# A change to a kernel

A Trainium2 kernel in raw Bass. Each change is traced through the code before it is run; then its result is given, and at the end why.

## The inputs

From the reference program:

~~~python
kernel_name = 'mk_seq_preln_d1_jaxref_r4_102af7'
~~~

The reference program's inputs, by name, type and shape:

~~~text
L0_attn_x: float32 [8, 512, 256]
L0_attn_qkv_w: float32 [768, 256]
L0_attn_out_w: float32 [256, 256]
L0_ffn_w1_w: float32 [1024, 256]
L0_ffn_w1_s: float32 [1024]
L0_ffn_w2_w: float32 [1024, 256]
L0_ffn_w2_s: float32 [1024]
L0_ffn_h1_w: float32 [1024, 1024]
L0_ffn_h1_s: float32 [1024]
L0_ffn_h2_w: float32 [1024, 1024]
L0_ffn_h2_s: float32 [1024]
L0_ffn_w3_w: float32 [256, 1024]
L0_ffn_w3_s: float32 [256]
~~~

## The kernel

This version passes the check below. Parts that the changes do not touch are left out, as marked.

~~~python
import concourse.bass as bass
from concourse import mybir
from contextlib import ExitStack
F32 = mybir.dt.float32
F32R = mybir.dt.float32r
U16 = mybir.dt.uint16
I32 = mybir.dt.int32
ALU = mybir.AluOpType
ACT = mybir.ActivationFunctionType
AX = mybir.AxisListType
P = 128
NB, SEQ, EMB = 8, 512, 256
HEADS, HD = 16, 16
HID = 1024
NT = SEQ // P
NF = EMB // P
NH = HID // P
# ... lines 18 to 23 left out
UNITS = NT * HEADS // UH
# ... lines 25 to 29 left out
SM_RING = 3
STAT_RING = 4
# ... lines 32 to 39 stand in the diff
DEEP = 2 * NH
HALF = SEQ // 2
STEPS = UNITS + NT
SLOTS, SLOT = NH, HID
H1_AT, H2_AT, DN_AT, UP_AT = 0, NH, 2 * NH, 2 * NH + 2
CHUNKS = UP_AT + 4
DN_SLOTS, UP_SLOTS = (0, 1), (2, 3, 4, 5)
FIRST = {0: H1_AT, 1: H1_AT + 1, 2: UP_AT, 3: UP_AT + 1, 4: UP_AT + 2, 5: UP_AT + 3, 6: H1_AT + 6, 7: H1_AT + 7}
OTHERS = [n for n in range(CHUNKS) if n not in FIRST.values()]
CHECKS = (SLOTS + 6) // 2
# ... lines 50 to 61 left out
def layer_kernel(nc, x, qkvT, outT, ffn_w, ffn_s, s3row, rope, mask, small, out):
    x_v = x.rearrange("b (t p) e -> b p t e", p=P)
    out_v = out.rearrange("b (t p) e -> b t p e", p=P)
    qk_scratch = [[nc.dram_tensor(f"qk_scratch{c % 2}{f}", (2, PAIRS // NF, P, SEQ), F32, kind="Internal").ap()
                   for f in range(NF)] for c in range(2)]
    w_scratch = nc.dram_tensor("w_scratch", (P, CHUNKS * SLOT), F32, kind="Internal").ap()
    W_UP, W_H1 = 0, 2 * NF * HID
    W_H2 = W_H1 + NH * HID
    W_DN = W_H2 + NH * HID
    def chunk_of_weights(n):
        if n < DN_AT:
            layer, m = divmod(n, NH)
            at = (W_H1, W_H2)[layer]
            return ffn_w[:, at:at + NH * HID].rearrange("p (k o) -> p k o", o=HID)[:, :, m * P:(m + 1) * P]
        if n < UP_AT:
            at = W_DN + (n - DN_AT) * SLOT
            return ffn_w[:, at:at + SLOT].rearrange("p (k o) -> p k o", o=P)
        m = 2 * (n - UP_AT)
        return ffn_w[:, W_UP:W_H1].rearrange("p (u o) -> p u o", o=HID)[:, :, m * P:(m + 2) * P]
    ctx = ExitStack()
    with ctx:
        def sem(name):
            return ctx.enter_context(nc.semaphore(name))
# ... lines 85 to 88 left out
        def sb(name, shape, dt=F32, at=None):
            size = 4
            for n in shape[1:]:
                size *= n
            if at is None:
                at = used[0]
                used[0] = (at + size + 31) // 32 * 32
                assert used[0] <= base + arena_bytes, (name, used[0] - base, arena_bytes)
            return nc.alloc_sbuf_tensor_at(name, shape, dt, offset=at)
        W = sb("W", [P, SLOTS, SLOT], F32R)
        a_at = used[0]
        a_hi = sb("a_hi", [P, NH, SEQ], F32R)
        a_lo = sb("a_lo", [P, NH, SEQ], F32R)
        b_at = used[0]
        b_hi = sb("b_hi", [P, NH, SEQ], F32R)
        b_lo = sb("b_lo", [P, NH, SEQ], F32R)
        a_sum = sb("a_sum", [P, NH, SEQ], at=a_at)
        a_act = sb("a_act", [P, NH, SEQ], at=a_at + NH * SEQ * 4)
        b_sum = sb("b_sum", [P, NH, SEQ], at=b_at)
        b_act = sb("b_act", [P, NH, SEQ], at=b_at + NH * SEQ * 4)
        x2_hi = sb("x2_hi", [P, NF, SEQ], F32R, at=b_at)
        x2_lo = sb("x2_lo", [P, NF, SEQ], F32R, at=b_at + NF * SEQ * 4)
        silu = sb("silu", [P, 4, HALF], at=b_at + 2 * NF * SEQ * 4)
        stage_a = sb("stage_a", [P, SLOTS, SLOT], at=a_at)
        stage_b = sb("stage_b", [P, 6, SLOT], at=b_at + 2 * NF * SEQ * 4)
        Ks = sb("Ks", [P, PAIRS, SEQ], F32R)
# ... lines 115 to 119 left out
        x_in = sb("x_in", [P, NT, EMB])
        rot = sb("rot", [P, 2, SEQ], at=x_at)
        x1 = sb("x1", [P, NT, EMB])
# ... lines 123 to 129 stand in the diff
        k_at = used[0]
        k = sb("k", [P, NF, SEQ])
        xn2 = sb("xn2", [P, NT, EMB], at=k_at)
        v_even = sb("v_even", [P, NT, EMB])
        v_odd = sb("v_odd", [P, NT, EMB])
        split = sb("split", [P, 4, SEQ], F32R)
        split_first = sb("split_first", [P, 4, SEQ], F32R, at=pt_at)
        inv_sum = sb("inv_sum", [P, EMB])
        rinv_wide = sb("rinv_wide", [P, HEADS, HD])
        Vg = sb("Vg", [HEADS * NGLOB, EMB])
# ... lines 140 to 158 left out
        low_sum = sb("low_sum", [P, CHECKS + 1])
        low_all = sb("low_all", [P, 1])
        exact_int = sb("exact_int", [1, 1], I32)
        qkv_w = sb("qkv_w", [P, NF, 3 * EMB])
        out_w = sb("out_w", [P, NF, EMB])
        scales = sb("scales", [P, 4, NH])
        s3 = sb("s3", [P, EMB])
        cos_sin = sb("cos_sin", [P, 2, SEQ])
# ... lines 167 to 169 left out
        at = 0
        ident = consts[:, at:at + P]
        at += P
        headmask = consts[:, at:at + HPT]
        at += HPT
        minus_half = consts[:, at:at + 1]
        at += 1
        assert at + UH * NGLOB + 4 * UH == small.shape[1]
# ... lines 178 to 183 left out
        def v_bank(b, t):
            if b == 1:
                return bank[t // 2][:, t % 2 * EMB:(t % 2 + 1) * EMB]
            return bank[4 + t % 2][:, 0:EMB]
        def parts_of(b, f):
            return split_first if (b, f) == (0, 1) else split
        consts_loaded = sem("consts_loaded")
# ... lines 191 to 196 stand in the diff
        h1_staged = [sem(f"h1_staged{n}") for n in range(2)]
        up_staged = sem("up_staged")
        dn_staged = sem("dn_staged")
        h2_staged = [sem(f"h2_staged{n}") for n in range(NH // 2)]
        w_placed = sem("w_placed")
        late_seen = sem("late_seen")
# ... lines 203 to 206 left out
        split_saved = [[sem(f"split_saved{f}{kind}") for kind in "qk"] for f in range(NF)]
# ... lines 208 to 211 left out
        low_summed = sem("low_summed")
# ... lines 213 to 269 left out
        mul_done = sem("mul_done")
# ... lines 271 to 275 left out
        deep_split = sem("deep_split")
        down_done = sem("down_done")
# ... lines 278 to 284 stand in the diff
            return r + 2 < NB
        def tile_at(n, lag):
# ... lines 287 to 289 left out
        def _(sp):
            def save_split(b, f, kind):
                sp.wait_ge(split_done, 2 * NF * b + 2 * f + kind + 1)
                if b >= 2:
                    if kind:
# ... lines 295 to 304 stand in the diff
                used = UNITS * b + GROUPS * (t - 1) + GROUPS // NF * (f + 1)
                wait(sp, s_done, 2 * used)
                pairs = slice(f * PAIRS // NF, (f + 1) * PAIRS // NF)
                for half in range(2):
                    rows = slice(half * PARTS * HD, (half + 1) * PARTS * HD)
                    sp.dma_start(Qs[rows, pairs, half, :].bitcast(F32),
                                 qk_scratch[b % 2][f][0].rearrange("s p c -> p s c")[rows, :, t * P:(t + 1) * P])\
                        .then_inc(q_stacked[f], 16)
            def load_keys(b, f):
                sp.wait_ge(split_saved[f][1], 16 * SAVES * (b + 1))
                wait(sp, s_done, HALVES * b)
                sp.dma_start(Ks[:, f * PAIRS // NF:(f + 1) * PAIRS // NF, :].bitcast(F32),
                             qk_scratch[b % 2][f][1].rearrange("s p c -> p s c")).then_inc(k_stacked[f], 16)
            def load_first_stacks(b):
                for f in range(NF):
                    load_queries(b, 0, f)
                    load_keys(b, f)
            def save_weights(n):
                src = chunk_of_weights(n)
                sp.dma_start(w_scratch[:, n * SLOT:(n + 1) * SLOT].rearrange("p (k o) -> p k o", o=src.shape[2]), src)\
                    .then_inc(scratch_written[n], 16)
            def load_weights(n, slot):
                sp.wait_ge(scratch_written[n], 16)
                sp.dma_start(W[:, slot, :].bitcast(F32), w_scratch[:, n * SLOT:(n + 1) * SLOT])\
                    .then_inc(w_loaded[slot], 16)
            def load_x(b):
                wait(sp, rope_done, 2 * NF * b)
                sp.dma_start(x_in[:, :, :], x_v[b]).then_inc(x_loaded, 16)
            def load_x1(b):
                if b:
                    sp.wait_ge(y_copied, 16 * b)
                    sp.wait_ge(xn2_done, NT * b)
                sp.dma_start(x1[:, :, :], x_v[b]).then_inc(x1_loaded, 16)
            def store_y(b):
                for t in range(NT):
                    sp.wait_ge(y_done, NT * b + t + 1)
                    sp.dma_start(out_v[b, t], y_acc[:, t, :]).then_inc(y_stored, 16)
            def copy_x1(b):
                if b:
                    sp.wait_ge(y_stored, 16 * NT * b)
                else:
                    sp.wait_ge(low_summed, CHECKS + 1)
                sp.wait_ge(x1_added, NT * (b + 1))
                sp.dma_start(y_acc[:, :, :], x1[:, :, :]).then_inc(y_copied, 16)
            def beside_attention(r):
                deep = max(r, 0) * DEEP
                shift = 0 if r >= 0 else SHIFT
                for n in range(UNITS):
                    if has_a(r) and n % 2 and n < LATER:
                        load_queries(r + 1, n // GROUPS + 1, n % GROUPS // 2)
                    if r >= 0:
                        sp.wait_ge(deep_done, deep + n + 1)
                        if n < NH:
                            load_weights(H2_AT + n, n)
                        elif n - NH in DN_SLOTS:
                            load_weights(DN_AT + n - NH, n - NH)
                        elif r + 1 < NB:
                            if n - NH in UP_SLOTS:
                                load_weights(UP_AT + UP_SLOTS.index(n - NH), n - NH)
                            else:
                                load_weights(H1_AT + n - NH, n - NH)
                    if r == 0 and 4 <= n < 4 + SLOTS:
                        save_weights(FIRST[n - 4])
                    if r >= 0 and has_q(r):
                        if n in (4, 5, 6, 7):
                            save_split(r + 2, (n - 4) // 2, n % 2)
                        if n == 8 and r + 3 < NB:
                            load_x(r + 3)
# ... lines 373 to 378 stand in the diff
                            save_weights(OTHERS[2 * n - 28])
                            save_weights(OTHERS[2 * n - 27])
                if has_q(r):
                    load_first_stacks(r + 2)
            sp.dma_start(x_in[:, :, :], x_v[0]).then_inc(x_loaded, 16)
            sp.dma_start(consts[:, :], small).then_inc(consts_loaded, 16)
            sp.dma_start(qkv_w[:, :, :], qkvT).then_inc(qkv_loaded, 16)
            sp.dma_start(cos_sin[:, :, :], rope).then_inc(rope_loaded, 16)
# ... lines 387 to 403 stand in the diff
            for r in range(NB):
                if r:
                    sp.wait_ge(down_done, NT * r)
# ... lines 407 to 410 left out
                if r + 1 < NB:
                    load_x1(r + 1)
                sp.wait_ge(gated_done, GATED * (r + 1))
                for slot in UP_SLOTS:
                    load_weights(H1_AT + slot, slot)
                beside_attention(r)
            store_y(NB - 1)
            sp.wait_ge(y_stored, 16 * NT * NB)
        @block.tensor
        def _(pe):
# ... lines 421 to 449 left out
            def qk_projection(r, n):
                b, f, kind = r + 2, n // 2, n % 2
# ... lines 452 to 455 left out
                col = kind * EMB + f * P
# ... lines 457 to 470 left out
            def v_projection(r, tiles=range(NT)):
                b = r + 2
                for t in tiles:
# ... lines 474 to 476 left out
                    elif t < 2:
# ... lines 478 to 480 left out
                    for kk in range(NF):
                        mm = nc.tensor.matmul(v_bank(b, t), xnT[:, kk, t * P:(t + 1) * P],
                                              qkv_w[:, kk, 2 * EMB:3 * EMB], start=(kk == 0), stop=(kk == NF - 1))
                    mm.then_inc(v_done, 1)
            def values_of_first(r):
# ... lines 486 to 488 left out
                for kk in range(NF):
                    mm = nc.tensor.matmul(MISC[0:HEADS * NGLOB, 0:EMB],
                                          xnG[:, kk, :, :].rearrange("p h j -> p (h j)"),
                                          qkv_w[:, kk, 2 * EMB:3 * EMB], start=(kk == 0), stop=(kk == NF - 1))
                mm.then_inc(vg_done, 1)
            def scores(a, n):
# ... lines 495 to 499 left out
                if a == 0 and n == 0:
                    pe.wait_ge(q_zeroed, 2)
# ... lines 502 to 508 stand in the diff
                for half in range(2):
                    for c2 in range(2):
# ... lines 511 to 537 left out
            def weighted_values(a, n):
                i, g = n // GROUPS, n % GROUPS
                f = g * UH // HPT
                pe.wait_ge(cur_kept, UNITS * a + n + 1)
                if i:
                    pe.wait_ge(prev_kept, LATER * a + n - GROUPS + 1)
                if g == 0:
                    wait(pe, pv_kept, NT * a + i)
                out = bank[7][:, f * P:(f + 1) * P]
                v = (v_even, v_odd)[g % 2]
                for side in ((1, 0) if i else (1,)):
                    for c in range(UH):
                        col = f * P + 32 * c
                        mm = nc.tensor.matmul(out[32 * c:32 * c + 32, :], v[:, i - 1 + side, col:col + 32],
                                              PT[:, n % 2, side, c, :], start=(g == 0 and side == 1),
                                              stop=(g == GROUPS - 1 and side == (0 if i else 1) and i < 2),
                                              skip_group_check=True)
                if g == GROUPS - 1:
                    if i > 1:
                        pe.wait_ge(vg_kept, a + 1)
                        pe.wait_ge(glob_kept, 2 * a + i - 1)
                        for f in range(NF):
                            mm = nc.tensor.matmul(bank[7][:, f * P:(f + 1) * P], Vg[:, f * P:(f + 1) * P], PgT[:, :],
                                                  start=False, stop=(f == NF - 1), skip_group_check=True)
                    pe.wait_ge(rinv_spread, NT * a + i + 1)
                    for f in range(NF):
                        mm = nc.tensor.transpose(
                            bank[7][:, EMB + f * P:EMB + (f + 1) * P],
                            rinv_wide[:, f * HPT:(f + 1) * HPT, :].rearrange("p h d -> p (h d)"), ident)
                mm.then_inc(pv_done, 1)
            def out_projection(r, i):
# ... lines 569 to 574 stand in the diff
                mm.then_inc(o_done, 1)
            def ln2_transposes(r, i):
                a = r + 1
                misc_free(r, f"n{i}")
                pe.wait_ge(xn2_done, NT * a + i + 1)
                for f in range(NF):
                    mm = nc.tensor.transpose(MISC[:, f * P:(f + 1) * P], xn2[:, i, f * P:(f + 1) * P], ident)
                mm.then_inc(ln2_turned, 1)
            def gated_tile(r, s, general):
                half, m = s // NH, s % NH
                if s < 4:
                    if r:
                        pe.wait_ge(y_done, NT * (r - 1) + s + 1)
                    elif s == 0:
                        pe.wait_ge(s_free, HALVES)
                    elif s == 2:
                        pe.wait_ge(v_kept, 2 * NT * 2)
                else:
                    pe.wait_ge(mul_done, GATED * r + s - 3)
                if m == 0:
                    pe.wait_ge(x2lo_done, NT * r + NT // 2 * (half + 1))
                slot = UP_SLOTS[m // 2]
                if half == 0 and m % 2 == 0:
                    if r:
                        pe.wait_ge(w_loaded[slot], 16 * 3 * r)
                    elif m == 0:
                        pe.wait_ge(w_placed, SLOTS)
                cols = slice(half * HALF, (half + 1) * HALF)
                for u in range(2):
                    for kk in range(NF):
                        col = ((u * NF + kk) * 2 + m % 2) * P
                        lhsT = W[:, slot, col:col + P]
                        for part, h in enumerate((x2_hi, x2_lo)):
# ... lines 608 to 610 left out
                            mm = nc.tensor.matmul(bank[DOWN_BANKS[s % 4]][:, u * HALF:(u + 1) * HALF],
                                                  lhsT.bitcast(F32) if general else lhsT, rhs,
                                                  start=(kk == 0 and part == 0), stop=(kk == NF - 1 and part == 1))
                mm.then_inc(gated_done, 1)
            def deep_quarter(r, n, quarter, general):
# ... lines 616 to 624 stand in the diff
                    elif m in UP_SLOTS:
                        pe.wait_ge(w_loaded[m], 16 * (3 * r + 1 + layer))
                    else:
                        wait(pe, w_loaded[m], 16 * (2 * r + layer))
                for kk in (2 * quarter, 2 * quarter + 1):
                    if n == 0:
                        pe.wait_ge(up_split, GATED * r + NH + kk + 1)
# ... lines 632 to 634 left out
                    for part, h in enumerate((h_hi, h_lo)):
# ... lines 636 to 638 left out
                        mm = nc.tensor.matmul(bank[n % 2][:, :], lhsT.bitcast(F32) if general else lhsT, rhs,
                                              start=(kk == 0 and part == 0), stop=(kk == NH - 1 and part == 1))
                if quarter == 3:
                    mm.then_inc(deep_done, 1)
            def down_tile(r, t, general):
                if t < 2:
                    if has_a(r):
                        pe.wait_ge(s_free, HALVES * (r + 2))
                    else:
                        pe.wait_ge(mul_done, GATED * (r + 1))
# ... lines 649 to 653 left out
                for kk in range(NH):
                    if t == 0:
                        pe.wait_ge(deep_split, DEEP * r + NH + kk + 1)
                    rhs = W[:, kk // 4, kk % 4 * EMB:(kk % 4 + 1) * EMB]
                    for part, h in enumerate((a_hi, a_lo)):
# ... lines 659 to 661 left out
                        mm = nc.tensor.matmul(bank[DOWN_BANKS[t]][:, 0:EMB], lhsT,
                                              rhs.bitcast(F32) if general else rhs,
                                              start=(kk == 0 and part == 0), stop=(kk == NH - 1 and part == 1))
                mm.then_inc(down_done, 1)
# ... lines 666 to 672 stand in the diff
                    deep_quarter(r, n, 0, general)
                if with_a and 0 <= t < UNITS:
                    turn_cur(a, t)
                if with_f and n < DEEP:
# ... lines 677 to 690 stand in the diff
                    down_tile(r, n - DEEP, general)
                if with_q and nq in LN1_STEPS:
# ... lines 693 to 697 left out
                if with_a:
# ... lines 699 to 702 left out
                    if n in (UNITS + 1, UNITS + 2):
                        ln2_transposes(r, n - UNITS)
            def beside_attention(r, general, first=0):
                for n in range(first, STEPS):
                    step(r, n, general)
                    if r == -1 and n >= UNITS:
                        v_projection(r, [n - UNITS])
                if has_q(r):
                    if r >= 0:
                        v_projection(r)
                    values_of_first(r)
# ... lines 714 to 729 left out
            exact = pe.value_load(exact_int[0:1, 0:1], min_val=0, max_val=1)
            def rounds(general):
# ... lines 732 to 738 stand in the diff
            with pe.If(exact):
                rounds(False)
# ... lines 741 to 743 left out
        def _(act):
# ... lines 745 to 748 left out
            def split_hi(r, n):
                b, f, kind = r + 2, n // 2, n % 2
                act.wait_ge(rope_done, 2 * NF * b + n + 1)
                if (b, f) == (1, 0):
                    act.wait_ge(split_saved[0][kind], 16 * SAVES)
                elif b:
                    act.wait_ge(split_saved[1 - f][kind], 16 * SAVES * (b + f))
                nc.scalar.activation(parts_of(b, f)[:, 2 * kind, :], (q, k)[kind][:, f, :], ACT.Copy,
                                     scale=SPLIT_SCALE[kind]).then_inc(qkhi_done, 1)
            def keep_v(r):
# ... lines 759 to 763 left out
                for t in range(NT):
                    act.wait_ge(v_done, NT * b + (t | 1 if b == 1 else t) + 1)
                    for unit, v in enumerate((v_even, v_odd)):
# ... lines 767 to 791 left out
            def gelu(r, layer, part):
                m0, m1 = GELU_TILES[part]
# ... lines 794 to 797 left out
            def keep_x2hi(a, i):
                act.wait_ge(ln2_turned, NT * a + i + 1)
# ... lines 800 to 818 stand in the diff
                        act.wait_ge(h1_staged[n // 2], 16)
                    elif n == 4:
                        act.wait_ge(up_staged, 16)
                    elif n == 6:
                        act.wait_ge(dn_staged, 16)
                    words = stage_a[:, 2 * n:2 * n + 2, :] if n < SLOTS // 2 else stage_b[:, 2 * n - SLOTS:2 * n - SLOTS + 2, :]
                    words = words.rearrange("p s c -> p (s c)").bitcast(U16)
                    halves = words[:, 0:4 * SLOT:2]
                else:
                    act.wait_ge(late_seen, SLOTS - 1)
                    halves = seen[:, :].bitcast(U16)[:, 0:2 * SLOT:2]
                wait(act, low_summed, n)
                nc.scalar.activation(halves if n == CHECKS else junk[:, :], halves, ACT.Copy,
                                     accum_out=low_sum[:, n:n + 1]).then_inc(low_summed, 1)
            def gated(r):
                def up_hi(s):
                    half, m = s // NH, s % NH
                    cols = slice(half * HALF, (half + 1) * HALF)
                    act.wait_ge(mul_done, GATED * r + s + 1)
                    nc.scalar.copy(a_hi[:, m, cols], a_act[:, m, cols]).then_inc(uphi_done, 1)
                for s in range(GATED):
                    act.wait_ge(gated_done, GATED * r + s + 1)
                    if s >= 4:
                        act.wait_ge(mul_done, GATED * r + s - 3)
                    nc.scalar.activation(silu[:, s % 4, :], bank[DOWN_BANKS[s % 4]][:, 0:HALF], ACT.Silu,
# ... lines 844 to 850 stand in the diff
                a, with_a, with_q, with_f = r + 1, has_a(r), has_q(r), r >= 0
                for n in range(STEPS):
                    nq = n if r >= 0 else n - SHIFT
                    if r == -1:
                        stage_later(n)
                    if with_q and nq - 1 in LN1_STEPS:
                        keep_xnT(r, nq - 1 - LN1_STEPS[0])
                    if with_q and 0 <= nq - QK_STEP - 2 < 2 * NF:
                        split_hi(r, nq - QK_STEP - 2)
                    if with_f and n in (NH, 2 * NH):
                        gelu(r, n // NH - 1, 3)
                    if with_a:
                        if n == 14:
                            keep_globals(a, 0)
                        if n < UNITS:
                            exponentials(a, n)
                        if GROUPS <= n - T_LAG < UNITS:
                            keep_prev(a, n - T_LAG)
                        if n == UNITS:
                            keep_x2hi(a, 0)
                        if n == UNITS + 1:
                            keep_globals(a, 1)
                        if n in (UNITS + 2, UNITS + 3):
                            keep_x2hi(a, n - UNITS - 1)
                    if with_f and n % NH == 4 and n < 2 * NH:
                        gelu(r, n // NH, 0)
                    if with_f and n % NH == 6 and n < 2 * NH:
# ... lines 878 to 885 stand in the diff
                    keep_v(r)
            act.wait_ge(x_loaded, 16)
# ... lines 888 to 893 stand in the diff
            split_hi(-2, 1)
            check_weights(0)
            split_hi(-2, 2)
            check_weights(1)
            split_hi(-2, 3)
# ... lines 899 to 906 stand in the diff
        @block.vector
        def _(dve):
# ... lines 909 to 918 left out
            def rotary(b, n):
                dst = (q, k)[n % 2][:, n // 2, :]
# ... lines 921 to 923 left out
                nc.vector.tensor_tensor(dst, qk_bank(b, n)[:, :], cos_sin[:, 0, :], ALU.mult).then_inc(cos_done, 1)
                nc.vector.stream_shuffle(rot[:, n % 2, :], qk_bank(b, n)[:, :], [p ^ 1 for p in range(32)])\
                    .then_inc(rot_done, 1)
            def split_lo(b, n):
                f, kind = n // 2, n % 2
                dve.wait_ge(qkhi_done, 2 * NF * b + n + 1)
                nc.vector.scalar_tensor_tensor(parts_of(b, f)[:, 2 * kind + 1, :], (q, k)[kind][:, f, :],
                                               SPLIT_SCALE[kind], parts_of(b, f)[:, 2 * kind, :].bitcast(F32), ALU.mult, ALU.subtract)\
                    .then_inc(split_done, 1)
            def global_keys(b):
                dve.wait_ge(rope_done, 2 * NF * (b + 1))
                nc.vector.tensor_tensor(
                    Kg[:, :, :, :], k[:, :, 0:NGLOB].unsqueeze(2).broadcast_to([P, NF, HPT, NGLOB]),
                    headmask.unsqueeze(1).unsqueeze(3).broadcast_to([P, NF, HPT, NGLOB]), ALU.mult).then_inc(kg_done, 1)
# ... lines 938 to 949 left out
            def keep_vg(b):
# ... lines 951 to 953 left out
                nc.vector.tensor_tensor(
                    Vg[:, :].rearrange("p (h d) -> p h d", d=HD),
                    MISC[0:HEADS * NGLOB, 0:EMB].rearrange("p (h d) -> p h d", d=HD),
                    vg_mask[:, :].unsqueeze(2).broadcast_to([HEADS * NGLOB, HEADS, HD]), ALU.mult).then_inc(vg_kept, 1)
            def masked_min(a, n):
# ... lines 959 to 962 left out
                elif n >= SM_RING:
# ... lines 964 to 981 left out
            def keep_cur(a, n):
                dve.wait_ge(cur_turned, UNITS * a + n + 1)
                wait(dve, pv_done, UNITS * a + n - 1)
                if a == 0 and n == 0:
                    for kind in range(2):
                        dve.wait_ge(split_saved[1][kind], 16 * SAVES)
                nc.vector.tensor_copy(PT[:, n % 2, 1, :, :].rearrange("p c q -> p (c q)"), bank[5][:, :])\
                    .then_inc(cur_kept, 1)
            def keep_heads(a, i):
                dve.wait_ge(pv_done, UNITS * a + GROUPS * (i + 1))
                nc.vector.tensor_copy(inv_sum[:, :], bank[7][:, EMB:2 * EMB]).then_inc(inv_done, 1)
                dve.wait_ge(inv_done, NT * a + i + 1)
                nc.vector.tensor_tensor(featT[:, :, i * P:(i + 1) * P],
                                        bank[7][:, 0:EMB].rearrange("p (f q) -> p f q", f=NF),
                                        inv_sum[:, :].rearrange("p (f q) -> p f q", f=NF), ALU.mult)\
                    .then_inc(pv_kept, 1)
            def residual(a, i):
# ... lines 999 to 1001 left out
                nc.vector.tensor_tensor(x1[:, i, :], x1[:, i, :], MISC[:, 0:EMB], ALU.add).then_inc(x1_added, 1)
# ... lines 1003 to 1010 left out
            def keep_x2lo(a, i):
                dve.wait_ge(x2hi_done, NT * a + i + 1)
                nc.vector.tensor_tensor(
                    x2_lo[:, :, i * P:(i + 1) * P], MISC[:, 0:EMB].rearrange("p (f q) -> p f q", f=NF),
                    x2_hi[:, :, i * P:(i + 1) * P].bitcast(F32), ALU.subtract).then_inc(x2lo_done, 1)
            def keep_sum(r, n):
                layer, m = n // NH, n % NH
                dve.wait_ge(deep_done, DEEP * r + n + 1)
                nc.vector.tensor_scalar((b_sum, a_sum)[layer][:, m, :], bank[n % 2][:, :],
                                        scales[:, 2 + layer, m:m + 1], None, ALU.mult).then_inc(sum_kept, 1)
            def finish_y(r, t):
                ps = bank[DOWN_BANKS[t]][:, 0:EMB]
                dve.wait_ge(down_done, NT * r + t + 1)
                nc.vector.tensor_tensor(ps, ps, s3[:, :], ALU.mult).then_inc(down_scaled, 1)
                if t == 0:
                    dve.wait_ge(y_copied, 16 * (r + 1))
                dve.wait_ge(down_scaled, NT * r + t + 1)
# ... lines 1028 to 1041 stand in the diff
                nc.vector.tensor_reduce(low_all[:, :], low_sum[:, :], AX.X, ALU.max).then_inc(low_found, 1)
            def no_low_bits():
                dve.wait_ge(low_added, 1)
                nc.vector.tensor_scalar(exact_int[:, :], bank[0][0:1, 0:1], 0.0, None, ALU.is_ge).then_inc(low_ready, 1)
            def gated(r):
                for s in range(GATED):
                    half, m = s // NH, s % NH
                    if s == 2:
                        ln2_apply(r, NT - 1)
                    dve.wait_ge(silu_done, GATED * r + s + 1)
# ... lines 1052 to 1058 stand in the diff
                for n in range(STEPS):
                    nq = n if r >= 0 else n - SHIFT
# ... lines 1061 to 1068 left out
                    if with_a:
# ... lines 1070 to 1075 left out
                        if 0 <= n - T_LAG < UNITS:
                            keep_cur(a, n - T_LAG)
# ... lines 1078 to 1089 left out
                    if with_q:
# ... lines 1091 to 1097 left out
                            split_lo(b, nq - QK_STEP - 2)
                        if nq == GS_STEP:
# ... lines 1100 to 1107 stand in the diff
                    residual(a, NT - 1)
                if with_f:
# ... lines 1110 to 1125 left out
            split_lo(0, 2 * NF - 1)
            keep_global_scores(0)
# ... lines 1128 to 1135 stand in the diff
        @block.gpsimd
        def _(pool):
# ... lines 1138 to 1145 left out
            def spread_first(b):
                pool.wait_ge(xnT_done, NF * b + 1)
                wait(pool, vg_done, b)
                nc.gpsimd.tensor_copy(xnG[:, :, :, :], xnT[:, :, 0:NGLOB].unsqueeze(2).broadcast_to([P, NF, HEADS, NGLOB]))\
                    .then_inc(xg_done, 1)
            def rotary(b, n):
                dst = (q, k)[n % 2][:, n // 2, :]
# ... lines 1153 to 1157 left out
                nc.gpsimd.tensor_tensor(dst, dst, rot[:, n % 2, :], ALU.add).then_inc(rope_done, 1)
# ... lines 1159 to 1163 left out
            def spread_rinv(a, i):
                pool.wait_ge(rinv_done, NT * a + i + 1)
                wait(pool, pv_done, UNITS * a + GROUPS * i)
                nc.gpsimd.tensor_copy(rinv_wide[:, :, :], rinv[:, :].unsqueeze(2).broadcast_to([P, HEADS, HD]))\
                    .then_inc(rinv_spread, 1)
            def place_global(a, n):
# ... lines 1170 to 1174 left out
                elif a:
# ... lines 1176 to 1194 left out
            def place_weights(slot):
                if slot in UP_SLOTS:
                    pool.wait_ge(up_staged, 16)
                    j = UP_SLOTS.index(slot)
                    src = stage_b[:, 0:4, j * 2 * P:(j + 1) * 2 * P]
                else:
                    for n in range(2):
                        pool.wait_ge(h1_staged[n], 16)
                    src = stage_a[:, :, slot * P:(slot + 1) * P]
                nc.gpsimd.tensor_copy(W[:, slot, :].rearrange("p (k o) -> p k o", o=src.shape[2]), src).then_inc(w_placed, 1)
            def deep_lo(r, layer, part):
                hi, lo, full = ((b_hi, b_lo, b_act), (a_hi, a_lo, a_act))[layer]
                pool.wait_ge(gelu_done, 2 * len(GELU_TILES) * r + len(GELU_TILES) * layer + part + 1)
                for m in range(*GELU_TILES[part]):
                    nc.gpsimd.tensor_tensor(lo[:, m, :], full[:, m, :], hi[:, m, :].bitcast(F32), ALU.subtract)\
                        .then_inc(deep_split, 1)
            def gated(r):
                ln2(r, NT - 1)
                for s in range(GATED):
                    half, m = s // NH, s % NH
                    cols = slice(half * HALF, (half + 1) * HALF)
                    pool.wait_ge(uphi_done, GATED * r + s + 1)
                    nc.gpsimd.tensor_tensor(a_lo[:, m, cols], a_act[:, m, cols], a_hi[:, m, cols].bitcast(F32),
                                            ALU.subtract).then_inc(up_split, 1)
            def beside_attention(r):
# ... lines 1220 to 1227 stand in the diff
                    if with_a:
                        if 2 * GROUPS <= n + 1 < UNITS:
                            place_global(a, n + 1)
                        if (i := tile_at(n, 5)) is not None:
                            spread_rinv(a, i)
                        if n < UNITS + 1 and (i := tile_at(n, 8)) is not None:
                            ln2(a, i)
                            if r >= 0 and i < 2:
                                ln2_apply(a, i)
                        if r == -1 and n in (14, 15):
                            ln2_apply(a, n - 14)
                    if with_q and nq == 0:
                        ln1(b)
                    if with_q and nq == QK_STEP:
                        spread_first(b)
                    if with_q and 0 <= nq - QK_STEP - 1 < 2 * NF:
                        rotary(b, nq - QK_STEP - 1)
                    if with_f and n % NH == 5 and n < 2 * NH:
                        deep_lo(r, n // NH, 0)
                    if with_f and n % NH == 6 and n < 2 * NH:
                        deep_lo(r, n // NH, 1)
                    if with_a and 2 * GROUPS <= n - 1 < UNITS:
                        pack_global(a, n - 1)
                    if with_q and n == UNITS:
                        take_global_scores(b)
            for unit, v in enumerate((v_odd, v_even)):
# ... lines 1254 to 1256 left out
            for half in range(2):
                rows = slice((1 - half) * PARTS * HD, (2 - half) * PARTS * HD)
                wait(pool, q_zeroed, half)
                nc.gpsimd.memset(Qs[rows, :, half, :].bitcast(F32), 0.0).then_inc(q_zeroed, 1)
# ... lines 1261 to 1267 left out
            for slot in range(SLOTS):
                if slot not in UP_SLOTS:
                    place_weights(slot)
            take_global_scores(0)
            beside_attention(-1)
            for r in range(NB):
                gated(r)
                beside_attention(r)
def rope_tables(np):
    inv_freq = (np.float32(1.0) / np.float32(10000.0)
                ** (np.arange(0, HD, 2, dtype=np.float32) / np.float32(HD))).astype(np.float32)
    freqs = np.outer(np.arange(SEQ, dtype=np.float32), inv_freq).astype(np.float32)
# ... lines 1280 to 1284 left out
def masks(np):
    qi, kj = np.arange(P)[:, None], np.arange(P)[None, :]
    before, own = np.where(kj >= qi, 0.0, FAR_OFF), np.where(kj <= qi, 0.0, FAR_OFF)
    before_1 = np.where((kj >= qi) | (kj < NGLOB), 0.0, FAR_OFF)
    window = np.stack([np.concatenate([before, own], 1), np.concatenate([before_1, own], 1)], 1).astype(np.float32)
    rows = np.arange(P)
    headmask = np.where(rows[:, None] // HD == np.arange(HPT)[None, :], -SCALE, 0.0).astype(np.float32)
# ... lines 1292 to 1300 left out
def kernel(**inputs):
# ... lines 1302 to 1310 left out
    qkv = np.concatenate([qkv[:2 * EMB], qkv[2 * EMB:][order]], 0)
    ffn_w = np.concatenate([tiled(given[f"L0_ffn_{n}_w"].T).reshape(P, -1) for n in ("w1", "w2", "h1", "h2", "w3")], 1)
    ffn_s = np.stack([given[f"L0_ffn_{n}_s"].reshape(NH, P).T for n in ("w1", "w2", "h1", "h2")], 1)
    window, small = masks(np)
    arrays = {
        "x": given["L0_attn_x"], "qkvT": tiled(qkv.T), "outT": tiled(given["L0_attn_out_w"].T[order]),
        "ffn_w": ffn_w, "ffn_s": ffn_s, "s3row": given["L0_ffn_w3_s"].reshape(1, EMB),
# ... lines 1318 to 1321 left out
    for name, a in arrays.items():
        feed[f"in_{name}"] = np.ascontiguousarray(a)
        args.append(nc.dram_tensor(f"in_{name}", a.shape, mybir.dt.from_np(a.dtype), kind="ExternalInput").ap())
    args.append(nc.dram_tensor("y", (NB, SEQ, EMB), F32, kind="ExternalOutput").ap())
# ... lines 1326 to 1328 left out
~~~

## The check

Each version is built for the chip and then run in the instruction-level simulator with its race detector on. The run must end, and the outputs must be finite and agree with the reference within bounds. A version can fail by a data race, a semaphore race, a deadlock, NaN or inf, wrong values, a read of memory that it has not written, or a refusal by the build. The simulator fills memory that was never written with NaN and refuses most reads of bytes that still belong to an earlier tile. The race detector takes semaphore waits and drains, with what follows from them, as order. Queue order serves between TensorE's matmuls and transposes, except in the row-tile case below; on another engine it does not order a compute instruction's write after an earlier compute instruction's read, whatever the distance. It also counts as data races, when nothing orders them, two engines on one PSUM bank and 32-partition quadrant, reads included; two matmuls from different row tiles of one tiling mode into one bank and quadrant; and two Pool instructions in which different Q7 cores both read or both write the same 16 partitions, the cores being counted from each operand's start partition. A wait on an engine's compute instruction covers its earlier compute instructions. Most reads of SBUF or PSUM bytes last written under another tensor's name are refused, padding included.

## Change 1, to the kernel above

~~~diff
--- before.py
+++ after.py
@@ -32,8 +32,7 @@
 PARTS = 4
 PAIRS = HEADS // 2
 SPLIT_SCALE = (-SCALE, 1.0)
-Q_PARTS, K_PARTS = (0, 0, 1, 1), (2, 3, 2, 3)
-SAVES = PARTS
+SAVES = 2
 T_LAG, PV_LAG = 2, 3
 HALVES = 2 * UNITS
 GATED = 2 * NH
@@ -123,7 +122,6 @@
         y_at = used[0]
         y_acc = sb("y_acc", [P, NT, EMB])
         junk = sb("junk", [P, 2 * SLOT], U16, at=y_at)
-        seen = sb("seen", [P, SLOT], I32, at=y_at)
         featT = sb("featT", [P, NF, SEQ])
         xnT = sb("xnT", [P, NF, SEQ])
         q = sb("q", [P, NF, SEQ])
@@ -191,6 +189,7 @@
         qkv_loaded = sem("qkv_loaded")
         rope_loaded = sem("rope_loaded")
         msk_loaded = sem("msk_loaded")
+        out_loaded = sem("out_loaded")
         attn_loaded = sem("attn_loaded")
         scratch_written = [sem(f"scratch_written{n}") for n in range(CHUNKS)]
         w_loaded = [sem(f"w_loaded{n}") for n in range(SLOTS)]
@@ -278,7 +277,7 @@
         down_scaled = sem("down_scaled")
         y_done = sem("y_done")
         block = ctx.enter_context(nc.Block())
-        N_CONST = 3
+        N_CONST = 2
         def has_a(r):
             return r + 1 < NB
         def has_q(r):
@@ -295,10 +294,11 @@
                         sp.wait_ge(k_stacked[f], 16 * (b - 1))
                     else:
                         sp.wait_ge(q_stacked[f], 32 * NT * (b - 1))
-                rows = qk_scratch[b % 2][f][kind].rearrange("s (e a d) c -> a s e d c", e=2, a=PARTS)
-                for part, source in enumerate((Q_PARTS, K_PARTS)[kind]):
-                    sp.dma_start(rows[part].rearrange("s e d c -> (s e) d c"),
-                                 parts_of(b, f)[:, source, :].bitcast(F32)).then_inc(split_saved[f][kind], 16)
+                rows = qk_scratch[b % 2][f][kind].rearrange("s (p i j) c -> i j (s p) c", i=2, j=2)
+                for source in range(2):
+                    dst = rows[:, source] if kind else rows[source]
+                    sp.dma_start(dst.rearrange("r p c -> p r c"), parts_of(b, f)[:, 2 * kind + source, :].bitcast(F32)
+                                 .unsqueeze(1).broadcast_to([P, 2, SEQ])).then_inc(split_saved[f][kind], 16)
             def load_queries(b, t, f):
                 if t == 0:
                     sp.wait_ge(split_saved[f][0], 16 * SAVES * (b + 1))
@@ -373,6 +373,12 @@
                     if r == -1:
                         if n in (9, 11, 12, 13):
                             save_split(1, n // 12, int(n in (11, 13)))
+                        if n == 2:
+                            sp.dma_start(out_w[:, :, :], outT).then_inc(out_loaded, 16)
+                            load_x1(0)
+                        if n == 4:
+                            sp.dma_start(scales[:, :, :], ffn_s).then_inc(attn_loaded, 16)
+                            sp.dma_start(s3[:, :], s3row.broadcast_to([P, EMB])).then_inc(attn_loaded, 16)
                         if n == 12:
                             load_x(2)
                         if n >= 14:
@@ -387,17 +393,12 @@
             sp.dma_start(msk[:, :, :], mask).then_inc(msk_loaded, 16)
             for kind in range(2):
                 save_split(0, 0, kind)
-            save_split(0, 1, 0)
-            load_queries(0, 0, 0)
-            load_keys(0, 0)
-            save_split(0, 1, 1)
-            load_queries(0, 0, 1)
-            load_keys(0, 1)
-            sp.dma_start(out_w[:, :, :], outT).then_inc(attn_loaded, 16)
-            sp.dma_start(scales[:, :, :], ffn_s).then_inc(attn_loaded, 16)
-            sp.dma_start(s3[:, :], s3row.broadcast_to([P, EMB])).then_inc(attn_loaded, 16)
+            for kind in range(2):
+                save_split(0, 1, kind)
+            for f in range(NF):
+                load_queries(0, 0, f)
+                load_keys(0, f)
             load_x(1)
-            load_x1(0)
             beside_attention(-1)
             for n in OTHERS[4:]:
                 save_weights(n)
@@ -502,7 +503,7 @@
                 if n:
                     pe.wait_ge(s_free, HALVES * a + 2 * n)
                 elif a:
-                    pe.wait_ge(mul_done, GATED * a)
+                    pe.wait_ge(mul_done, GATED * a - 2)
                 else:
                     pe.wait_ge(rot_done, 2 * NF)
                 lo = 0 if i else P
@@ -569,6 +570,8 @@
                 a = r + 1
                 misc_free(r, f"o{i}")
                 pe.wait_ge(pv_kept, NT * a + i + 1)
+                if a == 0 and i == 0:
+                    pe.wait_ge(out_loaded, 16)
                 for f in range(NF):
                     mm = nc.tensor.matmul(MISC[:, 0:EMB], featT[:, f, i * P:(i + 1) * P], out_w[:, f, :],
                                           start=(f == 0), stop=(f == NF - 1))
@@ -616,9 +619,9 @@
                 layer, m = n // NH, n % NH
                 h_hi, h_lo = ((a_hi, a_lo), (b_hi, b_lo))[layer]
                 if quarter == 0:
-                    if n == 0:
-                        pe.wait_ge(mul_done, GATED * (r + 1))
-                    elif n >= 2:
+                    if n < 2:
+                        pe.wait_ge(mul_done, GATED * (r + 1) - 1 + n)
+                    else:
                         pe.wait_ge(sum_kept, DEEP * r + n - 1)
                     if m in DN_SLOTS:
                         wait(pe, w_loaded[m], 16 * (3 * r + layer))
@@ -666,7 +669,7 @@
             def step(r, n, general):
                 nq = n if r >= 0 else n - SHIFT
                 a, with_a, with_q, with_f = r + 1, has_a(r), has_q(r), r >= 0
-                t, u = n - T_LAG, n - PV_LAG
+                t = n - T_LAG
                 if with_a and n < UNITS:
                     scores(a, n)
                 if with_f and n < DEEP:
@@ -677,14 +680,16 @@
                     deep_quarter(r, n, 1, general)
                 if with_a and 0 <= t < UNITS:
                     turn_prev(a, t)
-                if with_a and n == UNITS:
-                    ln2_transposes(r, 0)
                 if with_a and n == UNITS + 1:
                     turn_globals(r, 1)
                 if with_f and n < DEEP:
                     deep_quarter(r, n, 2, general)
-                if with_a and 0 <= u < UNITS:
-                    weighted_values(a, u)
+                if with_a and n % 2 == 0:
+                    for u in (n - PV_LAG - 1, n - PV_LAG):
+                        if 0 <= u < UNITS:
+                            weighted_values(a, u)
+                if with_a and n == UNITS:
+                    ln2_transposes(r, 0)
                 if with_f and n < DEEP:
                     deep_quarter(r, n, 3, general)
                 if with_f and n >= DEEP:
@@ -732,7 +737,7 @@
                 beside_attention(-1, general, KNOWN)
                 for r in range(NB):
                     for s in range(GATED):
-                        if s == 3:
+                        if s == 5:
                             ln2_transposes(r - 1, NT - 1)
                         gated_tile(r, s, general)
                     beside_attention(r, general)
@@ -800,19 +805,16 @@
                 nc.scalar.copy(x2_hi[:, :, i * P:(i + 1) * P],
                                MISC[:, 0:EMB].rearrange("p (f q) -> p f q", f=NF)).then_inc(x2hi_done, 1)
             def stage_later(n):
-                if n == 0:
-                    act.dma_start(stage_b[:, 0:4, :].rearrange("p s c -> p (s c)"), ffn_w[:, W_UP:W_H1])\
-                        .then_inc(up_staged, 16)
                 if n == 1:
+                    act.wait_ge(low_summed, SLOTS // 2)
+                    act.wait_ge(w_placed, 4)
+                if n in (1, 3, 5, 7):
+                    j = n // 2
+                    act.dma_start(stage_a[:, 2 * j:2 * j + 2, :].rearrange("p s c -> p (s c)"),
+                                  ffn_w[:, W_H2 + 2 * j * SLOT:W_H2 + 2 * (j + 1) * SLOT]).then_inc(h2_staged[j], 16)
+                if n == 9:
                     act.dma_start(stage_b[:, 4:6, :].rearrange("p s c -> p (s c)"), ffn_w[:, W_DN:W_DN + 2 * SLOT])\
                         .then_inc(dn_staged, 16)
-                if 2 <= n < 2 + NH // 2:
-                    j = n - 2
-                    if j == 0:
-                        act.wait_ge(low_summed, SLOTS // 2)
-                        act.wait_ge(w_placed, 4)
-                    act.dma_start(stage_a[:, 2 * j:2 * j + 2, :].rearrange("p s c -> p (s c)"),
-                                  ffn_w[:, W_H2 + 2 * j * SLOT:W_H2 + 2 * (j + 1) * SLOT]).then_inc(h2_staged[j], 16)
             def check_weights(n):
                 if n < CHECKS:
                     if n % 2 == 0 and n < 4:
@@ -826,7 +828,7 @@
                     halves = words[:, 0:4 * SLOT:2]
                 else:
                     act.wait_ge(late_seen, SLOTS - 1)
-                    halves = seen[:, :].bitcast(U16)[:, 0:2 * SLOT:2]
+                    halves = stage_a[:, 0, :].bitcast(U16)[:, 0:2 * SLOT:2]
                 wait(act, low_summed, n)
                 nc.scalar.activation(halves if n == CHECKS else junk[:, :], halves, ACT.Copy,
                                      accum_out=low_sum[:, n:n + 1]).then_inc(low_summed, 1)
@@ -844,7 +846,7 @@
                                          scale=scales[:, 0, s % NH:s % NH + 1]).then_inc(silu_done, 1)
                     if s:
                         up_hi(s - 1)
-                    if s == 2:
+                    if s == 4:
                         keep_x2hi(r, NT - 1)
                 up_hi(GATED - 1)
             def beside_attention(r):
@@ -878,8 +880,10 @@
                         gelu(r, n // NH, 1)
                     if with_f and n % NH == 7 and n < 2 * NH:
                         gelu(r, n // NH, 2)
-                    if r == -1 and n in (4, 5, 6):
-                        check_weights(n)
+                    if r == -1 and n in (2, 4):
+                        check_weights(SLOTS // 2 + n // 2 - 1)
+                    if r == -1 and n == 11:
+                        check_weights(CHECKS - 1)
                     if r == -1 and n == 13:
                         check_weights(CHECKS)
                 if with_q:
@@ -888,6 +892,7 @@
             for n in range(2):
                 act.dma_start(stage_a[:, 4 * n:4 * n + 4, :].rearrange("p s c -> p (s c)"),
                               ffn_w[:, W_H1 + 4 * n * SLOT:W_H1 + 4 * (n + 1) * SLOT]).then_inc(h1_staged[n], 16)
+            act.dma_start(stage_b[:, 0:4, :].rearrange("p s c -> p (s c)"), ffn_w[:, W_UP:W_H1]).then_inc(up_staged, 16)
             keep_xnT(-2, 0)
             keep_xnT(-2, 1)
             split_hi(-2, 0)
@@ -899,8 +904,8 @@
             keep_v(-2)
             check_weights(2)
             check_weights(3)
+            beside_attention(-1)
             act.wait_ge(attn_loaded, 16 * N_CONST)
-            beside_attention(-1)
             for r in range(NB):
                 gated(r)
                 beside_attention(r)
@@ -1028,15 +1033,13 @@
                 nc.vector.tensor_tensor(y_acc[:, t, :], y_acc[:, t, :], ps, ALU.add).then_inc(y_done, 1)
             def look_at_late(j):
                 if j == 1:
-                    dve.wait_ge(low_summed, CHECKS)
                     dve.wait_ge(h2_staged[0], 16)
                 else:
                     dve.wait_ge(late_seen, j - 1)
                     if j % 2 == 0:
                         dve.wait_ge(h2_staged[j // 2], 16)
-                words = [stage_a[:, i, :].bitcast(I32) for i in (0, j)]
-                nc.vector.tensor_tensor(seen[:, :], words[0] if j == 1 else seen[:, :], words[1], ALU.bitwise_or)\
-                    .then_inc(late_seen, 1)
+                first = stage_a[:, 0, :].bitcast(I32)
+                nc.vector.tensor_tensor(first, first, stage_a[:, j, :].bitcast(I32), ALU.bitwise_or).then_inc(late_seen, 1)
             def low_bits():
                 dve.wait_ge(low_summed, CHECKS + 1)
                 nc.vector.tensor_reduce(low_all[:, :], low_sum[:, :], AX.X, ALU.max).then_inc(low_found, 1)
@@ -1052,7 +1055,7 @@
                     nc.vector.scalar_tensor_tensor(a_act[:, m, half * HALF:(half + 1) * HALF],
                                                    bank[DOWN_BANKS[s % 4]][:, HALF:SEQ], scales[:, 1, m:m + 1],
                                                    silu[:, s % 4, :], ALU.mult, ALU.mult).then_inc(mul_done, 1)
-                    if s == 2:
+                    if s == 4:
                         keep_x2lo(r, NT - 1)
             def beside_attention(r):
                 a, b, with_a, with_q, with_f = r + 1, r + 2, has_a(r), has_q(r), r >= 0
@@ -1100,8 +1103,8 @@
                             global_keys(b)
                         if n == UNITS:
                             take_global_min(b)
-                    if r == -1 and 1 <= n - 5 < SLOTS:
-                        look_at_late(n - 5)
+                    if r == -1 and 1 <= n - 4 < SLOTS:
+                        look_at_late(n - 4)
                     if r == -1 and n == KNOWN - 1:
                         no_low_bits()
                 if with_a:
@@ -1128,8 +1131,8 @@
             take_global_min(0)
             keep_vg(0)
             dve.wait_ge(msk_loaded, 16)
+            beside_attention(-1)
             dve.wait_ge(attn_loaded, 16 * N_CONST)
-            beside_attention(-1)
             for r in range(NB):
                 gated(r)
                 beside_attention(r)
@@ -1220,8 +1223,8 @@
                 a, b, with_a, with_q, with_f = r + 1, r + 2, has_a(r), has_q(r), r >= 0
                 for n in range(STEPS):
                     nq = n if r >= 0 else n - SHIFT
-                    if r == -1 and n in (4, 5, 6, 7):
-                        place_weights(UP_SLOTS[n - 4])
+                    if r == -1 and n in (1, 2, 3, 4):
+                        place_weights(UP_SLOTS[n - 1])
                     if with_f and n in (NH, 2 * NH):
                         deep_lo(r, n // NH - 1, 2)
                         deep_lo(r, n // NH - 1, 3)
~~~

### Trace

1. Hunks in order.
- SAVES becomes 2; Q_PARTS and K_PARTS go.
- `seen` goes; `out_loaded` is added; N_CONST becomes 2.
- `save_split`: two broadcast DMAs into `qk_scratch`.
- `out_w` and `load_x1(0)` move to n == 2, `scales` and `s3` to n == 4 of round -1.
- SP prologue: four saves, then the loads.
- `scores`: `mul_done` wait 2 lower. `out_projection`: waits `out_loaded`.
- `deep_quarter`: `mul_done` waits for n = 0, 1.
- `step`: `weighted_values` in pairs on even n (PT, bank 7); `ln2_transposes(r, 0)` behind them.
- Last `ln2_transposes` at s == 5; `keep_x2hi` and `keep_x2lo` at s == 4.
- `stage_later`, `check_weights`, up staging and `place_weights` retimed.
- `look_at_late` ORs in place into `stage_a[:, 0]` and loses its `low_summed` wait.
- `attn_loaded` waits move behind `beside_attention(-1)`.

2. Constants. PARTS*HD = 64 rows per half. `g * UH // HPT`, four 32-row blocks and `n % GROUPS // 2` as f give UH = 4, GROUPS = 4, UNITS = 16, LATER = 12, STEPS = 20. HALVES = 32, GATED = 16, DEEP = 16, CHECKS = 7.

3. `save_split` layout. With PAIRS // NF = 4, the pattern `s (p i j) c` has p = 32, so (s p) = 128 partitions, and the stride of s (128 rows) equals 32 × 4 rows, so the merge is regular. Source partition s·32+p goes to rows 4p+2i+j. Rows 0..63 hold p 0..15, one head, matching the half split in `load_queries`. Q: source = i, copied over j. K: source = j, copied over i. Row (i, j) pairs Q part i with K part j: all four products. Each destination element is named once; the Trainium skill (DMA: Bandwidth & Descriptors) allows a repeating source. Two DMAs give 32 = 16·SAVES per save, and every printed wait uses SAVES.

4. SP prologue and n == 2, 4. `save_split(0, 1, 1)` waits `split_done` ≥ 4, which needs no Q or K load. `out_projection` is the reader of `out_w` and waits `out_loaded`. `scales` and `s3` are read in `gated`, `keep_sum`, `finish_y`, all with r ≥ 0, after `attn_loaded` ≥ 32. The wait of `residual` on `x1_loaded` is left out. SP reaches n == 2 after `load_queries(1-tile)` at n = 1, needing only units 0, 1 scored: no cycle.

5. `scores` at n = 0 waits `mul_done` ≥ 16a−2, so gated tiles s ≤ 13 are consumed; tiles 14, 15 sit in `DOWN_BANKS[2]`, `[3]`. `down_tile` waits `s_free` for t < 2, and `gated_tile` at r = 0 waits `s_free` for s = 0 and `v_kept` (banks 0, 1 for b = 1) for s = 2. So `DOWN_BANKS[0:2]` are the score banks and `[2:4]` are the deep banks 0, 1. Score banks were last used by s = 12, 13: count 14 covers them.

6. `deep_quarter`: n = 0 writes bank 0, waits 16(r+1)−1, covering s = 14; n = 1 writes bank 1, waits 16(r+1), covering s = 15. The listing of DOWN_BANKS is left out. In either order n = 0, quarter 0 also waits `up_split` ≥ 16r+9 only, so the mapping matters; [2] = bank 0 is what the counts assume.

7. Paired `weighted_values`: does the two-slot PT ring deadlock? At even n PE runs u = n−4, n−3. `keep_cur(t)` at DVE step t+2 waits `pv_done` ≥ t−1, units 0..t−2.
- PE step 4: `turn_cur(2)`, then u = 0, 1, needing `cur_kept` ≥ 2 (DVE steps 2, 3). Met.
- DVE step 4: `keep_cur(2)` needs unit 0, done in PE step 4. DVE step 5: `keep_cur(3)` needs unit 1, done.
- PE step 5: `turn_cur(3)` reuses bank 5 after `keep_cur(2)`: met.
- PE step 6: `turn_cur(4)` needs `keep_cur(3)`, met; `turn_prev(4)` is the first; u = 2, 3 need `cur_kept` ≥ 4.
- u = 3 needs `rinv_spread` ≥ 1, Pool at lag 5; it ran at PE step 6 before as well.
- u = 4 moves from step 7 to 8 and waits `pv_kept` ≥ 1; `keep_heads(0)` needs `pv_done` ≥ 4, from step 6. Met.
- Last: step 18 runs u = 14, 15; all 16 units are covered.
Odd units keep their step, even units slip one. At even step n, `turn_prev(n−2)` precedes the pair and reuses its bank after `keep_prev(n−3)`, which needs unit n−5, run at step n−2. No cycle in the printed lines.

8. `ln2_transposes(r, 0)` now follows u = 12, 13 at step 16. ACT `keep_prev(14)` at step 16 precedes `keep_x2hi(a, 0)` and needs unit 12, still ahead of the transposes. `misc_free` is left out; the order of MISC users on PE is unchanged.

9. s == 5: PE tile 4 waits `mul_done` ≥ 1, then transposes. ACT `keep_x2hi` after silu 4 needs them; they need `xn2_done` from DVE s == 2, and PE gets there without ACT's step 5. `x2lo_done` for half 1 is needed at s = 8. Tile 8 waits `mul_done` ≥ 5 and DVE's `keep_x2lo` after s = 4. Closed.

10. Staging. `low_summed` order: 0..3, 4 (n = 2), 5 (n = 4), 6 (n = 11), 7 (n = 13), each waiting `low_summed` ≥ n. Checks 4, 5 read `stage_b[:, 0:4]` after `up_staged`; 6 waits `dn_staged` from n = 9. h2 staging at n = 1 waits `low_summed` ≥ 4 and `w_placed` ≥ 4, the four non-UP placements of Pool's prologue, the readers of h1 in `stage_a`. `stage_b` is fresh in the prologue. Pool's UP placements wait `up_staged`.

11. `look_at_late(j)` at DVE step j+4; `h2_staged[j//2]` is issued at ACT steps 1, 3, 5, 7, ahead of DVE steps 5, 6, 8, 10. Chain on `late_seen` ≥ j−1 orders the in-place writes. Both inputs start at partition 0. The dropped `low_summed` wait guarded `junk` against `seen`, which is gone. Check 7 waits `late_seen` ≥ 7 (DVE step 11) and works in place under the name `stage_a`. Weights for H2 come from `w_scratch`, so the clobbered `stage_a[:, 0]` feeds nothing else.

12. `junk` against `y_acc`: `copy_x1(0)` waits `low_summed` ≥ 8, covering check 6. `stage_a` against `a_act` at round 0: DVE's write waits `silu_done`, after check 7; `low_bits` on DVE waits `low_summed` ≥ 8. `x2_hi`, `x2_lo` end where `stage_b` starts; `silu` over `stage_b` follows `w_placed` ≥ 8 through PE, and PE's `exact` load follows the check chain.

13. No printed line leaves an unordered access or a cycle. The riskiest new access is `deep_quarter` n = 0 writing bank 0 behind `mul_done` ≥ 16(r+1)−1, which closes it with tile 14 in that bank; next come the paired `weighted_values`, where `wait(dve, pv_done, UNITS * a + n - 1)` closes the writes of `keep_cur` to PT. The version should pass.

Verdict before the run: it passes the check (chance of passing: 72 in 100).

### Result

The version passed the check. It also gave the right result on a Trainium2 chip.

## Why change 1 passed

A near version read memory that it had not written, or went out of bounds:

~~~text
RuntimeError: Attempt to read data for sbuf tensor seen_72 (id: 30) accessed memory that's potentially conflicting with
  - stage_a_61 (line 96, 
~~~

From that version to this one:

~~~diff
--- before.py
+++ after.py
@@ -123,5 +123,4 @@
         y_acc = sb("y_acc", [P, NT, EMB])
         junk = sb("junk", [P, 2 * SLOT], U16, at=y_at)
-        seen = sb("seen", [P, SLOT], I32, at=a_at)
         featT = sb("featT", [P, NF, SEQ])
         xnT = sb("xnT", [P, NF, SEQ])
@@ -830,5 +829,5 @@
                 else:
                     act.wait_ge(late_seen, SLOTS - 1)
-                    halves = seen[:, :].bitcast(U16)[:, 0:2 * SLOT:2]
+                    halves = stage_a[:, 0, :].bitcast(U16)[:, 0:2 * SLOT:2]
                 wait(act, low_summed, n)
                 nc.scalar.activation(halves if n == CHECKS else junk[:, :], halves, ACT.Copy,
@@ -1040,6 +1039,6 @@
                     if j % 2 == 0:
                         dve.wait_ge(h2_staged[j // 2], 16)
-                nc.vector.tensor_tensor(seen[:, :], seen[:, :], stage_a[:, j, :].bitcast(I32), ALU.bitwise_or)\
-                    .then_inc(late_seen, 1)
+                first = stage_a[:, 0, :].bitcast(I32)
+                nc.vector.tensor_tensor(first, first, stage_a[:, j, :].bitcast(I32), ALU.bitwise_or).then_inc(late_seen, 1)
             def low_bits():
                 dve.wait_ge(low_summed, CHECKS + 1)
~~~

The easiest place to break was the OR chain in `look_at_late`, which now accumulates in the bytes of `stage_a[:, 0, :]`. The deciding rule comes from the check's text: most reads of SBUF or PSUM bytes last written under another tensor's name are refused.

The near version declared `seen` with `at=a_at`, the address of `stage_a`. `seen` is SLOT × 4 = 4096 bytes per partition, exactly slot 0. Its `tensor_tensor(seen[:, :], seen[:, :], ...)` reads `seen` at j = 1, when those bytes were last written by the h2 staging DMA into `stage_a[:, 2 * j:2 * j + 2, :]`. The message names `seen_72` against `stage_a_61`. It prints no instruction, so this first read is the likely one.

In this version `first = stage_a[:, 0, :].bitcast(I32)` and the matching `halves` line keep the DMA write, the seven ORs and the last check under one name. `h2_staged[0]` ≥ 16, `h2_staged[j // 2]`, `late_seen` ≥ j − 1 and `late_seen` ≥ 7 order them. The earlier kernel's `seen` sat at `y_at` and read `words[0]` at j = 1, so it was written under its own name first.

The near version addresses the same bytes, so its refusal is likely a matter of names only; no run of it on a chip is shown.

The trace in hindsight. Step 11 decided it: the chain and check 7 work "under the name `stage_a`". Step 13 ranked bank 0 riskiest, while the near version broke on the name.

Step 4 is right that SP reaches n == 2 with only units 0, 1 scored: the one load before it is `load_queries(0, 1, 0)` at n = 1, with `used` = 2. It does not trace the loads at n == 4, which stand behind `load_queries(0, 1, 1)` at n = 3 and so need units 0 to 3 (`used` = 4). Step 6 gives only the first `up_split` count of quarter 0: its second kk waits for 16r+10, which does not change the conclusion.

Steps 2, 5, 6, 8 and the `residual` wait in step 4 rested on left-out lines (GROUPS, `DOWN_BANKS`, `misc_free`). The race-free run settles these for the checker.

To carry over. When a change moves an accumulator onto bytes that a DMA has just filled, check that its first read uses the tensor name the DMA wrote under, for example a `bitcast` view of that tensor rather than a second tensor at the same address, or that the second tensor is written under its own name first.
